# A change to a kernel

A Trainium2 kernel in raw Bass. Each change is traced through the code before it is run; then its result is given, and at the end why.

## The kernel

This version passes the check below. Parts that the changes do not touch are left out, as marked.

~~~python
import concourse.bass as bass
from concourse import mybir
from contextlib import ExitStack
F32 = mybir.dt.float32
BF16 = mybir.dt.bfloat16
F16 = mybir.dt.float16
I32 = mybir.dt.int32
I16 = mybir.dt.int16
ALU = mybir.AluOpType
ACT = mybir.ActivationFunctionType
AX = mybir.AxisListType
N = 3125
NT = 25
NP = 3136
NL = N - 24 * 128
E = 100000
NPC = NP + 12
CH = 128
NC = 782
EP = NC * CH
W = 4
WS = 2
LH = 795
NW = NP // W
NI = NC + NW - 1
NJ = 14
D = 96
# ... lines 28 to 34 stand in the diff
    def __init__(self, sem):
        self.sem, self.n = sem, 0
    def up(self):
        self.n += 1
        return 1
class Kern:
    def __init__(self, nc, ctx):
        self.nc, self.ctx, self.sems = nc, ctx, {}
        self.own = {e: Count(self.S("step_" + e)) for e in "vapg"}
        self.PS = ctx.enter_context(nc.psum_tensor("PS", [128, 4096], F32))
    def S(self, name):
        if name not in self.sems:
            self.sems[name] = self.ctx.enter_context(self.nc.semaphore(name))
        return self.sems[name]
    def bank(self, i, n=1):
        return self.PS[:, 512 * i:512 * (i + n)]
    def sb(self, st, name, shape, dt):
        return st.enter_context(self.nc.sbuf_tensor(name, shape, dt))
def meet(e, K, k):
    e.sem_inc(K.S("meet"), 1)
    e.wait_ge(K.S("meet"), 5 * k)
def bcast_in(ap, n, m):
    return ap.unsqueeze(2).to_broadcast([ap.shape[0], n, m])
def bcast_out(ap, n, m):
    return ap.unsqueeze(1).to_broadcast([ap.shape[0], n, m])
def tiles(g):
    return min(4, NT - 4 * g)
def gsl(d_, g):
    return d_[:, 384 * g:384 * g + 96 * tiles(g)]
def fl(ap):
    return ap.rearrange("p t d -> p (t d)")
GI = 5
SETS = 80
SET = 4 * GI
BLOCK = 6 * SET
SLOTS = NJ * BLOCK
PRESENT = [g for g in range(4 * SETS) if GI * (g // 2) < (LH, NI - LH)[g % 2]]
INDEX = {g: i for i, g in enumerate(PRESENT)}
DEEP = 2
RING = 4
HIGH_AT = {3 if j == 1 else 6 * (j - 1) + 1: j for j in range(1, NJ)}
TURN_AT = {4 if j == 1 else 6 * (j - 1) + 3: j for j in range(1, NJ)}
# ... lines 77 to 86 stand in the diff
def before(g):
    return sum(1 for p in PRESENT if p < g)
def alloc_build(K, st):
    sb = K.sb
    K.iotaM = sb(st, "iotaM", [128, 25 * W], I16)
    K.iotaX = sb(st, "iotaX", [128, 128], I16)
    K.KL = sb(st, "KL", [128, RING, 2, BLOCK, 2], I16)
    K.GS = sb(st, "GS", [128, 2, CH], I32)
    K.GD = sb(st, "GD", [128, 2, CH], I32)
    K.dl = sb(st, "dl", [128, CH], F32)
    K.over = sb(st, "over", [128, CH], F32)
    K.under = sb(st, "under", [128, CH], F32)
    K.hi = sb(st, "hi", [128, 2, CH], I32)
    K.key = sb(st, "key", [128, CH], F32)
    K.va = sb(st, "va", [128, CH], F32)
    K.lo = sb(st, "lo", [128, 2, CH], F32)
    K.wI = [sb(st, "wI%d" % h, [b - a, BLOCK], I32) for h, (a, b) in enumerate(PARTS)]
    K.turnW = sb(st, "turnW", [BLOCK, BLOCK], F32)
    K.bankA = sb(st, "bankA", [7, 4], F32)
    K.ct_at = K.nc.lookup_mloc(K.CT).addr
    K.win = sb(st, "win", [BLOCK, NJ], F32)
    K.cI = sb(st, "cI", [BLOCK, NJ], I32)
    K.i4 = sb(st, "i4", [BLOCK, NJ], F32)
    K.jI = sb(st, "jI", [BLOCK, NJ], I32)
    K.row0 = sb(st, "row0", [1, BLOCK], F32)
    K.col0 = sb(st, "col0", [BLOCK, 1], F32)
    K.zf = sb(st, "zf", [128, 1], F32)
    K.onef = sb(st, "onef", [1, 1], F32)
    K.oneh = sb(st, "oneh", [128, 1], F16)
    K.lw = sb(st, "lw", [128, 7], I32)
    K.le = sb(st, "le", [128, 7], F32)
    K.cc = sb(st, "cc", [128, 7], I32)
    K.oneS = sb(st, "oneS", [128, DEEP, SET, 128], F16)
    K.mov = sb(st, "mov", [128, DEEP, SET, 25 * W], F16)
    K.cs = sb(st, "cs", [128, 4], F32)
    with ExitStack() as st2:
        K.iotaS = sb(st2, "iotaS", [128, SLOTS], I16)
# ... lines 124 to 134 stand in the diff
ZG1, ZG2 = 3500, 10500
ZV = ZG2 + 4500
ZA = ZV + 18500
def build_gpsimd(g, K):
    S, own = K.S, K.own["g"]
    g.iota(K.jI[:, :], [[12 * 4 * GI, NJ]], base=0, channel_multiplier=0).then_inc(S("iota"), 1)
    g.iota(K.cc[:, :], [[128, 7]], base=0, channel_multiplier=1).then_inc(S("iota"), 1)
    g.iota(K.iotaS[:, 0:BLOCK], [[GI, 12], [LH, 2], [1, GI]], base=0, channel_multiplier=0,
           allow_small_or_imprecise_dtypes=True).then_inc(S("iota"), 1)
    g.memset(K.identf[:, :], 0.0).then_inc(own.sem, own.up())
    g.wait_ge(own.sem, own.n)
    g.affine_select(out=K.identf[:, :], in_=K.identf[:, :], compare_op=ALU.not_equal, fill=1.0, base=0,
                    pattern=[[-1, 128]], channel_multiplier=1).then_inc(S("identf"), 1)
    g.wait_ge(S("identf"), 1)
    g.tensor_copy(K.identb[:, :], K.identf[:, :]).then_inc(S("identb"), 1)
    g.iota(K.iotaX[:, :], [[1, 128]], base=0, channel_multiplier=0,
           allow_small_or_imprecise_dtypes=True).then_inc(S("iota"), 1)
    g.iota(K.iotaM[:, :], [[1, 25 * W]], base=1, channel_multiplier=0,
           allow_small_or_imprecise_dtypes=True).then_inc(S("iota"), 1)
    g.iota(K.iotaS[:, BLOCK:SLOTS], [[GI, 12 * (NJ - 1)], [LH, 2], [1, GI]], base=GI * 12, channel_multiplier=0,
           allow_small_or_imprecise_dtypes=True).then_inc(S("iota"), 1)
    def gather(j):
        g.indirect_dma_start(out=K.GS[0:BLOCK, j % 2, :], out_offset=None, in_=K.srcp,
                             in_offset=bass.IndirectOffsetOnAxis(ap=K.cI[:, j:j + 1], axis=0)
                             ).then_inc(S("gs_in%d" % (j % 2)), 16)
        g.indirect_dma_start(out=K.GD[0:BLOCK, j % 2, :], out_offset=None, in_=K.dstp,
                             in_offset=bass.IndirectOffsetOnAxis(ap=K.cI[:, j:j + 1], axis=0)
                             ).then_inc(S("gd_in%d" % (j % 2)), 16)
    def keys(j):
        p = slice(0, BLOCK)
        g.wait_ge(S("gd_in%d" % (j % 2)), 16 * (j // 2 + 1))
        g.tensor_scalar(K.dl[p, :], K.GD[p, j % 2, :], K.win[:, j:j + 1], 1.0, ALU.subtract, ALU.add).then_inc(own.sem, own.up())
        g.wait_ge(own.sem, own.n)
        g.tensor_scalar(K.over[p, :], K.dl[p, :], 1.0, None, ALU.is_ge).then_inc(own.sem, own.up())
        g.tensor_scalar(K.under[p, :], K.dl[p, :], float(W), None, ALU.is_le).then_inc(own.sem, own.up())
        g.wait_ge(S("hi"), j + 1)
        g.tensor_scalar(K.key[p, :], K.hi[p, j % 2, :], 1.0, None, ALU.mult).then_inc(own.sem, own.up())
        g.wait_ge(own.sem, own.n)
        g.tensor_tensor(K.key[p, :], K.dl[p, :], K.key[p, :], ALU.add).then_inc(own.sem, own.up())
        g.tensor_tensor(K.over[p, :], K.over[p, :], K.under[p, :], ALU.mult).then_inc(own.sem, own.up())
        g.wait_ge(own.sem, own.n)
        if j:
            g.wait_ge(S("key_turned"), j)
        g.tensor_tensor(K.va[p, :], K.over[p, :], K.key[p, :], ALU.mult).then_inc(S("key"), 1)
    g.wait_ge(S("slot_w"), 1)
    gather(0)
    g.memset(K.CTf[:, 0:ZG1], 0.0).then_inc(S("zero"), 1)
    keys(0)
    g.wait_ge(S("slot_w"), 2)
    gather(1)
    g.memset(K.CTf[:, ZG1:ZG2], 0.0).then_inc(S("zero"), 1)
    for j in range(1, NJ):
        if j + 1 < NJ:
            if j + 1 == PARTS[2][0]:
                g.wait_ge(S("slot_w"), 3)
            g.wait_ge(S("key"), j)
            g.wait_ge(S("lo"), j)
            gather(j + 1)
        keys(j)
    g.wait_ge(S("key"), NJ)
    g.wait_ge(S("lo"), NJ)
def build_sync(q, K):
    S = K.S
    ends = K.dstp[:, CH - 1:CH]
    q.dma_start(K.lw[:, 0:6], ends[0:768, :].rearrange("(t p) s -> p (t s)", p=128),
                allow_slow_non_contiguous=True).then_inc(S("lw_in"), 16)
# ... lines 201 to 213 stand in the diff
    q.wait_ge(S("gs_out"), 16)
# ... lines 215 to 311 stand in the diff
    step = own.sem
    v.memset(K.lw[:, 6:7], 32000).then_inc(S("lw_set"), 1)
    v.memset(K.zf[:, :], 0.0).then_inc(S("zf"), 1)
    v.memset(K.onef[:, :], 1.0)
    for q in range(4):
        v.memset(K.bankA[:, q:q + 1], float(PSUM_AT + BANK_BYTES * q))
    v.memset(K.oneh[:, :], 1.0).then_inc(step, own.up())
    v.wait_ge(S("iota"), 3)
    v.tensor_scalar(K.row0[:, :], K.iotaS[0:1, 0:BLOCK], float(W), None, ALU.mult).then_inc(step, own.up())
    K.row0_at = own.n
    v.wait_ge(S("item0"), 1)
    v.tensor_copy(K.col0[:, :], K.bank(5)[0:BLOCK, 0:1]).then_inc(step, own.up())
    v.wait_ge(step, own.n)
    v.tensor_scalar(K.i4[:, :], K.jI[:, :], K.col0[:, 0:1], None, ALU.add).then_inc(step, own.up())
    v.wait_ge(S("lw_in"), 32)
    v.tensor_scalar(K.lw[:, :], K.lw[:, :], WS, None, ALU.logical_shift_right).then_inc(step, own.up())
    v.wait_ge(step, own.n)
    v.tensor_scalar(K.le[:, :], K.lw[:, :], float(NW - 1), None, ALU.min).then_inc(step, own.up())
    v.wait_ge(step, own.n)
    v.tensor_tensor(K.le[:, :], K.le[:, :], K.cc[:, :], ALU.add).then_inc(step, own.up())
    v.wait_ge(step, own.n)
    def passes(h, t):
        a, b = PARTS[h]
        v.tensor_scalar(K.past[:, t, 0:BLOCK * (b - a)], K.iotaS[:, BLOCK * a:BLOCK * b], K.le[:, t:t + 1], None, ALU.is_gt
                        ).then_inc(S("past"), 1)
    def slots(h):
        a, b = PARTS[h]
        cols, ps = slice(a, b), K.bank(4)[0:BLOCK, a:b]
        v.wait_ge(S("passed"), h + 1)
        v.scalar_tensor_tensor(out=K.win[:, cols], in0=ps, scalar=-float(W), in1=K.i4[:, cols], op0=ALU.mult, op1=ALU.add
                               ).then_inc(step, own.up())
        v.wait_ge(step, own.n)
        v.tensor_scalar(K.cI[:, cols], ps, float(NC - 1), None, ALU.min).then_inc(S("slot_w"), 1)
    def table(h):
        n = PARTS[h][1] - PARTS[h][0]
        v.wait_ge(S("windows"), h + 1)
        ps = K.bank(4)[0:n, 128:128 + BLOCK].rearrange("r (s q k) -> r s q k", q=4, k=GI)
        words = K.wI[h][:, :].rearrange("r (s w) -> r s w", w=SET)
        v.tensor_scalar(words[:, :, 0:4], ps[:, :, :, 0], float(K.ct_at), None, ALU.add).then_inc(step, own.up())
        banks = K.bankA[0:n, :].unsqueeze(1).unsqueeze(3).to_broadcast([n, BLOCK // SET, 4, GI - 1])
        v.tensor_tensor(words[:, :, 4:SET].rearrange("r s (q k) -> r s q k", q=4), ps[:, :, :, 1:GI], banks, ALU.add
                        ).then_inc(S("reg_set"), 1)
    for t in range(7):
        passes(0, t)
    v.wait_ge(S("identf"), 1)
    ident = K.identf[0:BLOCK, 0:BLOCK]
    v.tensor_scalar(K.turnW[:, :], ident, 2.0, None, ALU.mult).then_inc(step, own.up())
    first = ident[:, 0:BLOCK:GI].unsqueeze(2).to_broadcast([BLOCK, BLOCK // GI, GI - 1])
    v.wait_ge(step, own.n)
    v.tensor_tensor(K.turnW[:, :].rearrange("p (m k) -> p m k", k=GI)[:, :, 1:GI],
                    ident.rearrange("p (m k) -> p m k", k=GI)[:, :, 1:GI], first, ALU.subtract).then_inc(step, own.up())
    v.wait_ge(step, own.n)
    rest = K.turnW[:, :].rearrange("p (m k) -> p m k", k=GI)[:, :, 1:GI]
    v.tensor_scalar(rest, rest, 4.0, None, ALU.mult).then_inc(step, own.up())
    slots(0)
    v.wait_ge(S("iota"), 6)
    v.wait_ge(S("passed"), 1)
    for t in range(7):
        passes(1, t)
    def one_hots(out, iota, key, n):
        v_in = iota.rearrange("p (c two) -> p c two", two=2).unsqueeze(1).to_broadcast([128, SET, n // 2, 2])
        k_in = key.unsqueeze(2).to_broadcast([128, SET, n // 2, 2])
        return v.tensor_tensor(out.rearrange("p e (c two) -> p e c two", two=2), v_in, k_in, ALU.is_equal)
    def high(j):
        p = slice(0, BLOCK)
        v.wait_ge(S("gs_in%d" % (j % 2)), 16 * (j // 2 + 1))
        if j >= 2:
            v.wait_ge(S("key"), j - 1)
            v.wait_ge(S("key_turned"), j - 1)
        v.tensor_scalar(K.hi[p, j % 2, :], K.GS[p, j % 2, :], 7, 2, ALU.logical_shift_right, ALU.logical_shift_left
                        ).then_inc(S("hi"), 1)
        v.wait_ge(S("hi"), j + 1)
        v.scalar_tensor_tensor(out=K.lo[p, j % 2, :], in0=K.hi[p, j % 2, :], scalar=-32.0, in1=K.GS[p, j % 2, :],
                               op0=ALU.mult, op1=ALU.add).then_inc(S("lo"), 1)
    high(0)
    slots(1)
    v.memset(K.CTf[:, ZG2:ZV], 0.0).then_inc(S("zero"), 1)
    table(0)
    soft = softmax_pieces(v, K)
    for s in range(SETS):
        j, o = s // 6, SET * (s % 6)
        v.wait_ge(S("items"), j + 1)
        if s >= DEEP:
            v.wait_ge(S("counted"), before(4 * (s - DEEP) + 4))
        one_hots(K.oneS[:, s % DEEP, :, :], K.iotaX[:, :], K.KL[:, j % RING, 1, o:o + SET, :], 128)
        one_hots(K.mov[:, s % DEEP, :, :], K.iotaM[:, :], K.KL[:, j % RING, 0, o:o + SET, :], 25 * W).then_inc(S("one_hot"), 1)
        if s == 0:
            table(1)
        if s in HIGH_AT:
            high(HIGH_AT[s])
        for t in PAST_AT.get(s, ()):
            passes(2, t)
# ... lines 404 to 410 stand in the diff
            next(soft)
    v.wait_ge(step, own.n)
def load_windows(K, e, ety, s, rest):
    j, o = s // 6, SET * (s % 6)
    h = 0 if j == 0 else 1 if j < PARTS[2][0] else 2
    r = j - PARTS[h][0]
    e.wait_ge(K.S("reg_set"), h + 1)
    top = K.ct_at + 2 * W * (NW - 3)
    _, vals = K.nc.values_load_multi_w_load_instructions(
        K.wI[h][r:r + 1, o:o + (SET if rest else 4)], engines=[ety], min_val=K.ct_at, max_val=PSUM_AT + 4 * BANK_BYTES,
        skip_runtime_bounds_check_because="addresses made from a window's first destination by the staircase")
    starts = [(x.with_bounds(min_val=K.ct_at, max_val=top, guaranteed_mod_val=0, out_of_modulus=2) - K.ct_at) // 2
              for x in vals[0:4]]
    inside = [[(x.with_bounds(min_val=PSUM_AT + BANK_BYTES * q, max_val=PSUM_AT + BANK_BYTES * q + 4 * REL_MAX,
                              guaranteed_mod_val=0, out_of_modulus=4) - PSUM_AT) // 4
               for x in vals[4 + (GI - 1) * q:4 + (GI - 1) * (q + 1)]] for q in range(4 if rest else 0)]
    return starts, inside
def build_tensor(t, K):
    S, bank = K.S, K.bank
    t.wait_ge(K.own["v"].sem, K.row0_at)
    t.matmul(bank(5)[0:BLOCK, 0:1], K.row0[:, :], K.onef[:, :], start=True, stop=True).then_inc(S("item0"), 1)
    def sums(h):
        a, b = PARTS[h]
        for j in range(a, b):
            for t_ in range(7):
                if j == a:
                    t.wait_ge(S("past"), 7 * h + t_ + 1)
                m = t.matmul(bank(4)[0:BLOCK, j:j + 1], K.past[:, t_, BLOCK * (j - a):BLOCK * (j - a + 1)], K.oneh[:, :],
                             start=(t_ == 0), stop=(t_ == 6))
        m.then_inc(S("passed"), 1)
    def windows(h):
        a, b = PARTS[h]
        t.wait_ge(S("slot_w"), h + 1)
        if h:
            t.wait_ge(S("reg_set"), h)
        t.matmul(bank(4)[0:b - a, 128:128 + BLOCK], K.win[:, a:b], K.turnW[:, :], start=True, stop=True
                 ).then_inc(S("windows"), 1)
    def turn_items(j):
        t.wait_ge(S("key"), j + 1)
        if j:
            t.wait_ge(S("items"), j)
        t.transpose(bank(6)[:, 0:BLOCK], K.va[0:BLOCK, :], K.identf[0:BLOCK, 0:BLOCK])
        t.wait_ge(S("lo"), j + 1)
        t.transpose(bank(6)[:, BLOCK:2 * BLOCK], K.lo[0:BLOCK, j % 2, :], K.identf[0:BLOCK, 0:BLOCK]
                    ).then_inc(S("key_turned"), 1)
    def soft_turn(n, back):
        t.wait_ge(S("scan_v"), 2 * n + back + 1)
        if not back:
# ... lines 459 to 466 stand in the diff
    turn_items(0)
    windows(1)
    t.wait_ge(S("identb"), 1)
    t.wait_ge(S("zero"), 5)
    for g in PRESENT:
        s, o = g // 4, GI * (g % 4)
        if g % 4 == 0:
            starts = inside = to = None
            starts, inside = load_windows(K, t, mybir.EngineType.PE, s, True)
            t.wait_ge(S("one_hot"), s + 1)
        ps = bank(g % 4)[:, 0:25 * GI * W].rearrange("p (a c) -> p a c", a=25)
        for k in range(GI):
            to = ps[:, :, 0:W] if k == 0 else bass.AP(K.PS, inside[g % 4][k - 1], [[4096, 128], [GI * W, 25], [1, W]])
            t.matmul(to, K.oneS[:, s % DEEP, o + k, :], K.mov[:, s % DEEP, o + k, :].rearrange("p (a w) -> p a w", a=25),
                     start=(k == 0), stop=False, skip_group_check=True)
        if g >= 2:
            t.wait_ge(S("placed"), INDEX[g - 2] + 1)
        t.matmul(ps, K.identb[:, :], K.CT[:, :, bass.ds(starts[g % 4], GI * W)], start=False, stop=True, skip_group_check=True
                 ).then_inc(S("counted"), 1)
        if g == PRESENT[-1] or g // 4 != PRESENT[INDEX[g] + 1] // 4:
            if s == SUM_AT:
                sums(2)
            if s == SLOTS_AT:
                windows(2)
            if s in TURN_AT:
                turn_items(TURN_AT[s])
            if SOFT_AT.get(s) in SOFT_TURN:
                soft_turn(*SOFT_TURN[SOFT_AT[s]])
    t.wait_ge(S("counted"), len(PRESENT))
def build_scalar(a, K):
    S = K.S
    def keep_items(j):
        a.wait_ge(S("key_turned"), j + 1)
        if j >= RING:
            a.wait_ge(S("one_hot"), 6 * (j - RING) + 6)
        a.activation(K.KL[:, j % RING, :, :, :].rearrange("p k i two -> p (k i) two"),
                     bcast_in(K.bank(6)[:, 0:2 * BLOCK], 2 * BLOCK, 2), ACT.Copy).then_inc(S("items"), 1)
    a.wait_ge(S("zf"), 1)
    a.activation(K.CTf[:, ZV:ZA], K.zf[:, 0:1].to_broadcast([128, ZA - ZV]), ACT.Copy).then_inc(S("zero"), 1)
    keep_items(0)
    a.activation(K.CTf[:, ZA:ZT], K.zf[:, 0:1].to_broadcast([128, ZT - ZA]), ACT.Copy).then_inc(S("zero"), 1)
    a.wait_ge(S("zero"), 5)
    for i, g in enumerate(PRESENT):
        s = g // 4
        if g % 4 == 0:
            starts, _ = load_windows(K, a, mybir.EngineType.Activation, s, False)
        a.wait_ge(S("counted"), i + 1)
        a.activation(K.CT[:, :, bass.ds(starts[g % 4], GI * W)],
                     K.bank(g % 4)[:, 0:25 * GI * W].rearrange("p (a c) -> p a c", a=25), ACT.Copy).then_inc(S("placed"), 1)
# ... lines 516 to 524 stand in the diff
    sb = K.sb
    K.X = sb(st, "X", [128, NT, D], F32)
    K.hb = sb(st, "hb", [128, NT, D], F32)
    K.hTb = sb(st, "hTb", [96, 2, 512], F32)
    K.wr = sb(st, "wr", [96, 2, 96], F32)
    K.wsq = sb(st, "wsq", [96, 2, 96], F32)
    K.wqk = sb(st, "wqk", [96, 2, 24, 4], F32)
    K.ones96 = sb(st, "ones96", [96, 128], F32)
    K.wv4 = sb(st, "wv4", [96, 96], F32)
    K.sc = sb(st, "sc", [128, 4, 2], F32)
    K.QH = sb(st, "QH", [96, 2, 2, 2, 512], F16)
    K.RD = sb(st, "RD", [128, 2, 512], F32)
    K.ones32 = sb(st, "ones32", [128, 32], F16)
    K.sel = sb(st, "sel", [128, 1], F32)
def width(b):
    return min(512, NP - 512 * b)
X_IN = ((0, 4), (4, 12), (12, NT))
def qk_bank(b, n):
    return ((1, 2), (7, 4))[b % 2][n]
def proj_gpsimd(g, K):
    S, own = K.S, K.own["g"]
    g.memset(K.tri[:, :], 1.0).then_inc(own.sem, own.up())
    g.wait_ge(own.sem, own.n)
    g.affine_select(out=K.tri[:, :], in_=K.tri[:, :], compare_op=ALU.is_ge, fill=0.0,
                    base=0, pattern=[[1, 128]], channel_multiplier=-1).then_inc(S("tri"), 1)
    g.wait_ge(S("tri"), 1)
    g.wait_ge(S("last_edge"), 1)
def proj_sync(q, K):
    S = K.S
    def x_in(i, a, b):
        q.dma_start(K.X[:, a:b, :], K.x[128 * a:128 * b, :].rearrange("(t p) d -> p t d", p=128)
                    ).then_inc(S("x_in%d" % i), 16)
    x_in(0, *X_IN[0])
    for n, w in enumerate((K.qW, K.kW)):
        q.dma_start(K.wr[:, n, :], w).then_inc(S("w_in"), 16)
    x_in(1, *X_IN[1])
    x_in(2, X_IN[2][0], NT - 1)
    q.wait_ge(S("x_pad"), 1)
    q.dma_start(K.X[0:NL, NT - 1, :], K.x[3072:N, :]).then_inc(S("x_in2"), 16)
    q.dma_start(K.wv4[:, :], K.vW).then_inc(S("wv4_in"), 16)
    q.dma_start(K.WL[0:96, 0, :], K.Wv).then_inc(S("wl_in"), 16)
    q.dma_start(K.WL[0:96, 1, :], K.W2).then_inc(S("wl_in"), 16)
    q.dma_start(K.WL[96:97, 0, :], K.bv.rearrange("(o d) -> o d", o=1)).then_inc(S("wl_in"), 16)
    q.dma_start(K.WL[96:97, 1, :], K.b2.rearrange("(o d) -> o d", o=1)).then_inc(S("wl_in"), 16)
    def store(to, b, n, i):
# ... lines 570 to 572 left out
    for b in range(7):
# ... lines 574 to 579 left out
        if b in (0, 4):
            lo, hi = (0, 12) if b == 0 else (12, NT)
            q.wait_ge(S("x1"), 3 if b == 0 else 7)
            q.dma_start(K.x1_d[:, 96 * lo:96 * hi], fl(K.X[:, lo:hi, :])).then_inc(S("x1_out"), 16)
# ... lines 584 to 586 left out
def proj_vector(v, K):
    S, own = K.S, K.own["v"]
    step = own.sem
    v.memset(K.X[:, NT - 1, :], 0.0).then_inc(S("x_pad"), 1)
# ... lines 591 to 593 left out
    v.tensor_reduce(K.sel[:, :], K.identf[:, 0:128:32], AX.X, ALU.add).then_inc(S("deg_set"), 1)
# ... lines 595 to 597 left out
    bits = [sc[:, i, :].bitcast(I32) for i in range(4)]
    def stats(i):
        v.wait_ge(S("x_in%d" % i), 32 if i == 2 else 16)
        for t in range(*X_IN[i]):
            v.bn_stats(K.bns[:, t, :], K.X[:, t, :]).then_inc(step, own.up())
# ... lines 603 to 608 left out
    def norm(b):
        sl = slice(4 * b, 4 * b + tiles(b))
        for t in range(4 * b, 4 * b + tiles(b)):
            c = v.tensor_scalar(K.hb[:, t, :], K.X[:, t, :], K.mv[:, t, 0:1], K.rs[:, 2, t:t + 1], ALU.subtract, ALU.mult)
        c.then_inc(S("h0"), 1)
        v.wait_ge(S("h0"), b + 1)
        v.scalar_tensor_tensor(out=K.X[:, sl, :], in0=K.hb[:, sl, :], scalar=0.0, in1=K.X[:, sl, :], op0=ALU.max, op1=ALU.add
                               ).then_inc(S("x1"), 1)
    def scales():
        v.wait_ge(S("w_norm"), 1)
        v.tensor_reduce(sc[:, 0, :], K.bank(3)[:, 0:192].rearrange("p (n c) -> p n c", n=2), AX.X, ALU.max
# ... lines 620 to 623 left out
        v.reciprocal(sc[:, 1, :], sc[:, 0, :]).then_inc(step, own.up())
# ... lines 625 to 638 left out
        v.reciprocal(K.unsc, sc[:, 0, 0:1]).then_inc(step, own.up())
# ... lines 640 to 644 left out
    def last_edges():
# ... lines 646 to 649 left out
        v.memset(K.msk[:, :], 1.0).then_inc(step, own.up())
        v.wait_ge(step, own.n)
        v.tensor_tensor_scan(pf[:, 2, :], K.msk[:, :], pf[:, 1, :], 0.0, ALU.mult, ALU.add).then_inc(step, own.up())
        v.wait_ge(step, own.n)
        v.tensor_tensor(pf[:, 2, :], pf[:, 2, :], pf[:, 1, :], ALU.subtract).then_inc(step, own.up())
# ... lines 655 to 657 left out
        v.tensor_scalar(pf[:, 2, :], pf[:, 2, :], 1.0, 0.0, ALU.subtract, ALU.max).then_inc(step, own.up())
        v.wait_ge(step, own.n)
        v.tensor_copy(K.endI[:, :], pf[:, 2, :]).then_inc(S("last_edge"), 1)
        v.tensor_scalar(K.msk[:, :], K.degd, 0.0, None, ALU.is_gt).then_inc(step, own.up())
    def low(b):
        wb = width(b)
        for n in range(2):
            v.wait_ge(S("q_high"), 2 * b + n + 1)
            v.tensor_tensor(K.QH[:, b % 2, n, 1, 0:wb], K.bank(qk_bank(b, n))[0:96, 0:wb], K.QH[:, b % 2, n, 0, 0:wb],
                            ALU.subtract).then_inc(S("q_low"), 1)
# ... lines 668 to 675 left out
    v.reciprocal(K.rs[:, 2, :], K.rs[:, 1, :]).then_inc(step, own.up())
# ... lines 677 to 689 left out
def proj_scalar(a, K):
    S = K.S
    def rows(b):
# ... lines 693 to 713 left out
    rows(0)
    rows(1)
    rows(2)
    a.wait_ge(S("ln0_var"), 1)
    a.activation(K.rs[:, 1, :], K.rs[:, 0, :], ACT.Sqrt).then_inc(S("ln0_std"), 1)
    rows(3)
    rows(4)
    rows(5)
    h_copy(0)
    rows(6)
# ... lines 724 to 730 left out
    a.activation(K.small[:, 140:141], K.identf[:, 0:1], ACT.Exp)
def proj_tensor(t, K):
    S, bank = K.S, K.bank
    def turn(b):
# ... lines 735 to 739 left out
        for i in range(tiles(b)):
            m = t.transpose(bank((0, 3)[b % 2])[0:96, 128 * i:128 * i + 128], K.hb[:, 4 * b + i, :], K.identf[:, :])
# ... lines 742 to 803 left out
    sb = K.sb
    K.Eb = sb(st, "Eb", [128, NE_, 4, 512], F32)
    K.accS = sb(st, "accS", [128, 512], F32)
    K.xb = sb(st, "xb", [128, 1, 4, D], F32)
    K.rec = K.small[:, 104:136].rearrange("p (k c) -> p k c", k=2)
    K.Qb = sb(st, "Qb", [96, 2, 4, 512], F16)
    K.Kb = sb(st, "Kb", [96, NK, 4, 128], F16)
    K.cntv = [K.bank(5).bitcast(F16)[:, 0:512], K.bank(6).bitcast(F16)[:, 0:512]]
    K.accT = K.accS[:, 0:384].rearrange("p (i c) -> p i c", c=24)
# ... lines 813 to 815 left out
def q_pieces(b):
    c, end = 128 * B0[b], min(128 * (B0[b] + BN[b]), NP)
    while c < end:
        w = min(end, 512 * (c // 512) + 512) - c
        yield c, w
        c += w
def q_loaded(b):
    return 16 * sum(len(list(q_pieces(i))) for i in range(b % 2, b + 1, 2))
def attn_gpsimd(g, K):
    S = K.S
# ... lines 826 to 837 left out
def gamma(g, K, t):
    i = sum(t >= b for a, b in X_IN)
    g.indirect_dma_start(out=K.gG[:, t:t + 1], out_offset=None, in_=K.gs_d,
# ... lines 841 to 843 left out
    S = K.S
# ... lines 845 to 882 left out
def attn_tensor(p, K):
    S, bank = K.S, K.bank
# ... lines 885 to 912 left out
    def turn_sums(b):
# ... lines 914 to 916 left out
        for i in range(BN[b]):
            m = p.transpose(bank(7)[:, 128 * i:128 * i + 128], K.accS[:, 128 * i:128 * i + 128], K.identf[:, :])
# ... lines 919 to 936 left out
def attn_scalar(a, K):
    S = K.S
    a.wait_ge(S("attn_set"), 1)
    for it in range(len(ITS)):
        b, t, wb, na, r = dims(it)
        for k in range(2):
# ... lines 943 to 947 left out
            a.activation(e, ps, ACT.Exp, scale=K.unsc[0:r, :]).then_inc(S("score_exp"), 1)
    a.wait_ge(S("score_exp"), 2 * len(ITS))
    a.activation(K.small[:, 140:141], K.identf[:, 0:1], ACT.Sqrt)
def attn_vector(v, K):
    S, own = K.S, K.own["v"]
    step = own.sem
# ... lines 954 to 972 left out
    def add_result(b):
# ... lines 974 to 979 left out
        v.reciprocal(K.rec[:, 1, 0:k], K.rec[:, 0, 0:k]).then_inc(step, own.up())
# ... lines 981 to 999 left out
    sb = K.sb
    K.A = sb(st, "A", [128, NT, D], F32)
    K.H0 = sb(st, "hs0", [128, 3 * NT * D // 2], F32)
    K.HP = [K.H0[:, 0:NT * D].bitcast(F16).rearrange("p (t k d) -> p t k d", k=2, d=D), sb(st, "hs1", [128, NT, 2, D], F16)]
    K.tops = sb(st, "tops", [128, NG + 1], F32)
    K.peak = sb(st, "peak", [128, 2], F32)
    K.rise = sb(st, "rise", [1, 8], F32)
    K.up = sb(st, "up", [128, 2, 2], F32)
    K.row1 = sb(st, "row1", [1, 128], F32)
    K.TR = sb(st, "TR", [128, 4, D], F32)
    K.SG = sb(st, "SG", [128, 2, 4, D], F32)
    K.B = sb(st, "B", [128, NT, D], F32)
    K.ndis = K.small[:, 25:75].rearrange("p (k t) -> p k t", k=2)
    H0 = K.H0
    off = 2 * NT * D // 2
    K.HT = H0[0:97, off:off + 512]
# ... lines 1016 to 1020 left out
    K.GC = carve(4 * 297, 97).rearrange("p (k c) -> p k c", k=4)
    K.FW = carve(3 * 99, 96).rearrange("p (k c) -> p k c", k=3)
    K.WR = carve(2 * 96, 96).rearrange("p (k c) -> p k c", k=2)
    K.WT = carve(3 * 97, 96).rearrange("p (k c) -> p k c", k=3)
    K.AB = carve(3, 97)
    K.TG = carve(2 * 2 * 384).rearrange("p (k s t d) -> p k s t d", k=2, s=2, d=D)
# ... lines 1027 to 1037 left out
    S = K.S
# ... lines 1039 to 1064 left out
    S = K.S
# ... lines 1066 to 1071 left out
def prop_tensor(p, K):
    S, bank = K.S, K.bank
    def linear(c, src, n):
# ... lines 1075 to 1077 left out
        for i in range(n):
            m = p.transpose(bank(6)[0:96, 128 * i:128 * i + 128], src[:, i, :], K.identf[:, :])
# ... lines 1080 to 1117 left out
    def weights(m):
        if 1 <= m <= NPAIR:
# ... lines 1120 to 1123 left out
            p.transpose(bank(6)[0:96, 0:96], K.WR[:, n % 2, :], K.identf[0:96, 0:96]).then_inc(S("w_turned"), 1)
# ... lines 1125 to 1150 left out
    def turn_peaks(k):
        p.wait_ge(S("peaks"), k)
        for i in range(2 if k == 1 else 1):
            m = p.transpose(bank(6)[0:1, 128 * i:128 * i + 128], K.peak[:, i:i + 1], K.identf[:, :])
# ... lines 1155 to 1171 left out
    S = K.S
# ... lines 1173 to 1190 left out
    a.activation(K.rs[:, 1, :], K.rs[:, 0, :], ACT.Sqrt).then_inc(S("deg_std"), 1)
    for t in range(NT + 5):
        if t in L2_AT:
            kind, g = L2_AT[t]
            if kind == "mm":
                lin_copy(NG + g, tiles(g))
            elif kind == "add":
                std("ln3", g + 1, g % 2, g)
    for m in range(1, NPAIR + 2):
        if m <= NPAIR:
            n = m - 1
            a.wait_ge(S("w_turned"), n + 1)
            if n >= 3:
                a.wait_ge(S("w_joined"), n - 2)
            a.activation(K.WT[:, n % 3, 0:96], K.bank(6)[0:96, 0:96], ACT.Copy).then_inc(S("wt_kept"), 1)
        if m >= 2:
            n = m - 2
            i, k = PAIRS[n]
            r = 97 if k == 0 else 96
            a.wait_ge(S("w_joined"), n + 1)
            a.activation(K.GC[0:r, k, 99 * i:99 * i + 99], K.bank(7)[0:r, 0:99], ACT.Copy).then_inc(S("gc_kept"), 1)
def prop_vector(v, K):
    S, own = K.S, K.own["v"]
    step = own.sem
    A, B, SG, TR, dis = K.A, K.B, K.SG, K.TR, K.dis
    pf = K.rs
    v.memset(K.row1[:, :], 1.0)
    v.memset(K.HT[96:97, :], 1.0).then_inc(S("lin_set"), 1)
    def degrees():
        v.wait_ge(S("src_deg"), 1)
        v.tensor_reduce(K.degs, K.bank(FIRST - 1)[:, 0:NT * SRC_W].rearrange("p (a w) -> p a w", w=SRC_W), AX.X, ALU.add
                        ).then_inc(S("src_kept"), 1)
        v.wait_ge(S("src_kept"), 1)
        v.wait_ge(S("h2"), 7)
        v.tensor_scalar(pf[:, 0, :], K.degs, 1.0, None, ALU.max).then_inc(S("deg_max"), 1)
        v.wait_ge(S("deg_std"), 1)
        v.reciprocal(pf[:, 2, :], pf[:, 1, :])
        v.tensor_scalar(pf[:, 0, :], K.degs, 0.0, None, ALU.is_gt).then_inc(step, own.up())
        v.wait_ge(step, own.n)
        v.tensor_tensor(dis, pf[:, 2, :], pf[:, 0, :], ALU.mult).then_inc(step, own.up())
        v.wait_ge(step, own.n)
        v.tensor_tensor(pf[:, 0, :], dis, K.degd, ALU.mult).then_inc(step, own.up())
        v.tensor_reduce(K.peak[:, 1:2], dis, AX.X, ALU.max).then_inc(step, own.up())
        v.wait_ge(step, own.n)
        v.tensor_reduce(K.peak[:, 0:1], pf[:, 0, :], AX.X, ALU.max).then_inc(S("peaks"), 1)
# ... lines 1236 to 1242 stand in the diff
        for i in range(n):
            v.bn_stats(K.bns[:, o + i, :], src[:, i, :]).then_inc(step, own.up())
        v.wait_ge(step, own.n)
        for i in range(n):
            v.bn_aggr(K.mv[:, o + i, :], K.bns[:, o + i, :]).then_inc(step, own.up())
        v.wait_ge(step, own.n)
        v.tensor_scalar(K.rs[:, 0, o:o + n], K.mv[:, o:o + n, 1], 1e-5, None, ALU.add).then_inc(S(var), 1)
    def ln_apply(src, dst, g, slot):
        n, o = tiles(g), 4 * slot
        v.reciprocal(K.rs[:, 2, o:o + n], K.rs[:, 1, o:o + n]).then_inc(step, own.up())
        v.wait_ge(step, own.n)
        for i in range(n):
            v.tensor_scalar(dst[:, i, :], src[:, i, :], K.mv[:, o + i, 0:1], K.rs[:, 2, o + i:o + i + 1],
                            ALU.subtract, ALU.mult).then_inc(step, own.up())
        v.wait_ge(step, own.n)
        return v.tensor_scalar(dst[:, 0:n, :], dst[:, 0:n, :], 0.0, None, ALU.max)
    def split(src, k, g):
        n = tiles(g)
        up = UP if k < 2 else K.up[:, k - 2, 0:1]
        o = [K.HP[k % 2][:, 4 * g:4 * g + n, i, :] for i in range(2)]
        v.tensor_scalar(o[0], src, up, None, ALU.mult).then_inc(step, own.up())
        v.wait_ge(step, own.n)
        v.scalar_tensor_tensor(out=o[1], in0=src, scalar=up, in1=o[0], op0=ALU.mult, op1=ALU.subtract
                               ).then_inc(S("split_" + FIRST_KEYS[k]), 1)
        v.wait_ge(S("split_" + FIRST_KEYS[k]), g + 1)
    def xs(g):
        return B[:, 4 * g:4 * g + tiles(g), :]
    def l1_a(g):
        if 4 * g in (a for a, b in X_IN):
            i = [a for a, b in X_IN].index(4 * g)
            v.wait_ge(S("x_in%d" % i), 48 if i == 2 else 32)
        ln_stats(xs(g), g, g % 2, "ln1_var")
    def l1_b(g):
        if g >= 2:
            v.wait_ge(S("lin_made"), g - 1)
        v.wait_ge(S("ln1_std"), g + 1)
        ln_apply(xs(g), SG[:, g % 2, :, :], g, g % 2).then_inc(S("h1"), 1)
    def l1_c(g):
        n = tiles(g)
        ps = K.bank(7)[:, 0:96 * n].rearrange("p (t d) -> p t d", d=D)
        if 4 * g in (a for a, b in X_IN):
            gamma_sums([a for a, b in X_IN].index(4 * g))
        v.wait_ge(S("lin_made"), g + 1)
        v.wait_ge(step, own.n)
        v.scalar_tensor_tensor(out=TR[:, 0:n, :], in0=ps, scalar=0.0, in1=bcast_in(K.S1[:, 4 * g:4 * g + n], n, D),
# ... lines 1288 to 1307 left out
    def prop_out(dst, k, t):
        r = min(128, NP - 128 * t)
        v.wait_ge(S("propped"), 25 * k + t + 1)
        v.tensor_reduce(dst[0:r, :], K.bank(t % FIRST)[0:r, 0:2 * D].rearrange("p (k d) -> p d k", d=D), AX.X, ALU.add
# ... lines 1312 to 1353 left out
    def first_term(g):
# ... lines 1355 to 1360 left out
        v.tensor_reduce(K.tops[:, g:g + 1], SG[:, g % 2, 0:n, :].rearrange("p t d -> p (t d)"), AX.X, ALU.min).then_inc(step, own.up())
        split(SG[:, g % 2, 0:n, :], 2, g)
    def peak_row(k):
        r, bits = K.rise, K.rise[:, :].bitcast(I32)
        v.wait_ge(S("peaks_turned"), k)
        if k == 1:
            v.tensor_reduce(r[:, 0:2], K.bank(6)[0:1, 0:256].rearrange("p (k c) -> p k c", k=2), AX.X, ALU.max
# ... lines 1368 to 1372 left out
        else:
            v.tensor_reduce(r[:, 3:4], K.bank(6)[0:1, 0:128], AX.X, ALU.min).then_inc(step, own.up())
# ... lines 1375 to 1387 left out
        v.tensor_scalar(bits[:, 7:8], bits[:, 3:4], 14.0, None, ALU.subtract).then_inc(step, own.up())
# ... lines 1389 to 1394 left out
    def later_term(k, out, g):
# ... lines 1396 to 1401 left out
        c = v.tensor_tensor(out[:, sl, :], SG[:, s, 0:n, :], out[:, sl, :], ALU.subtract)
# ... lines 1403 to 1418 left out
    v.tensor_reduce(K.peak[:, 0:1], K.tops[:, 0:NG], AX.X, ALU.min).then_inc(S("peaks"), 1)
# ... lines 1420 to 1442 left out
def nodes(g):
    return slice(128 * MIX[g][0], min(128 * sum(MIX[g]), N))
# ... lines 1445 to 1450 left out
    K.O5 = carve(NT * 297).rearrange("p (t c) -> p t c", c=297)
    K.TT = carve(3 * 512, 97).rearrange("p (s c) -> p s c", s=3)
    K.LG = carve(NT * 3).rearrange("p (t c) -> p t c", c=3)
    K.LM = carve(NT)
    K.PR = carve(2 * 4 * D).rearrange("p (k t c) -> p k t c", k=2, t=4)
    K.HH = carve(NT * D).rearrange("p (t c) -> p t c", c=D)
    K.X3 = carve(NT * D).rearrange("p (t c) -> p t c", c=D)
    K.HC = carve(128 * NT, 96)
    K.BS = carve(len(MIX) * 6, 96).rearrange("p (g c) -> p g c", c=6)
    K.MV = carve(8, 96)
    K.GB = carve(2, 96)
    K.warm = carve(1)
def last_sync(q, K):
    S = K.S
    q.wait_ge(S("propped"), 100)
    for i, src in enumerate((K.gamma, K.beta)):
        q.dma_start(K.GB[:, i:i + 1], src.rearrange("(d o) -> d o", o=1)).then_inc(S("gb_in"), 16)
# ... lines 1468 to 1480 left out
    S = K.S
# ... lines 1482 to 1488 left out
def last_tensor(p, K):
    S, bank = K.S, K.bank
    def turn(t):
# ... lines 1492 to 1498 left out
        for k, src in enumerate((K.TG[:, 0, g % 2, t % 4, :], K.TG[:, 1, g % 2, t % 4, :], K.A[:, t, :], K.B[:, t, :])):
            m = p.transpose(bank((1, 2, 0)[s])[0:96, 128 * k:128 * k + 128], src, K.identf[:, :])
# ... lines 1501 to 1515 left out
    def columns(g):
# ... lines 1517 to 1520 left out
        for i in range(n):
            m = p.transpose(bank((5, 7)[g % 2])[0:96, 128 * i:128 * i + 128], K.HH[:, a + i, :], K.identf[:, :])
        m.then_inc(S("columns"), 1)
    def back(g):
# ... lines 1525 to 1531 left out
        for i in range(n):
            m = p.transpose(bank((0, 1, 2, 3, 4, 6, 0)[g])[:, 96 * i:96 * i + 96], K.HC[:, 128 * (a + i):128 * (a + i) + 128],
                            K.identf[0:96, 0:96])
# ... lines 1535 to 1546 left out
def last_scalar(a, K):
    S = K.S
# ... lines 1549 to 1559 left out
    def exponentials(g):
# ... lines 1561 to 1563 left out
        a.activation(lg, lg, ACT.Exp).then_inc(S("scale_exp"), 1)
    a.activation(K.warm, K.identf[:, 0:1], ACT.Exp)
# ... lines 1566 to 1574 left out
    a.activation(K.warm, K.identf[:, 0:1], ACT.Sqrt)
# ... lines 1576 to 1584 left out
def last_vector(v, K):
    S, own = K.S, K.own["v"]
    step = own.sem
# ... lines 1588 to 1590 left out
    def mix(g):
# ... lines 1592 to 1595 left out
        v.tensor_reduce(lg, Ov[:, sl, :, 96:99].rearrange("p t i c -> p t c i"), AX.X, ALU.add).then_inc(step, own.up())
        v.wait_ge(step, own.n)
        v.tensor_reduce(lm, lg, AX.X, ALU.max).then_inc(step, own.up())
        v.wait_ge(step, own.n)
        v.tensor_tensor(lg, lg, bcast_in(lm, n, 3), ALU.subtract).then_inc(S("less_top"), 1)
        v.wait_ge(S("scale_exp"), g + 1)
        v.tensor_reduce(lm, lg, AX.X, ALU.add).then_inc(step, own.up())
        v.wait_ge(step, own.n)
        v.reciprocal(lm, lm).then_inc(step, own.up())
# ... lines 1605 to 1636 left out
    v.reciprocal(MV[:, 7:8], MV[:, 3:4]).then_inc(step, own.up())
# ... lines 1638 to 1647 left out
def gnn_kernel(nc, x, srcp, dstp, ewp, qW, kW, vW, Wv, bv, W2, b2, w2, bb2, w3, bb3, w4, bb4,
               attn_w, attn_b, fus_w, fus_b, gamma, beta, out):
    with ExitStack() as ctx:
        K = Kern(nc, ctx)
        K.x, K.srcp, K.dstp, K.ewp, K.qW, K.kW, K.vW = x, srcp, dstp, ewp, qW, kW, vW
        K.Wv, K.bv, K.W2, K.b2, K.w2, K.bb2, K.w3, K.bb3, K.w4, K.bb4 = Wv, bv, W2, b2, w2, bb2, w3, bb3, w4, bb4
        K.attn_w, K.attn_b, K.fus_w, K.fus_b, K.gamma, K.beta, K.out = attn_w, attn_b, fus_w, fus_b, gamma, beta, out
        def dram(name, *shape, dt=F32):
            return nc.dram_tensor(name, shape, dt, kind="Internal").ap()
        K.gs_d = dram("gs_d", EP, 1)
        K.x1_d, K.t0_d, K.t1_d, K.x3_d = (dram(n + "_d", 128, NT * D) for n in ("x1", "t0", "t1", "x3"))
        K.qd, K.kd = dram("qd", 7, 4, 24, 4, 512, dt=F16), dram("kd", 7, 4, 24, 4, 512, dt=F16)
        K.CT = K.sb(ctx, "CT", [128, NT, NPC], F16)
        K.identb = K.sb(ctx, "identb", [128, 128], F16)
        K.identf = K.sb(ctx, "identf", [128, 128], F32)
        K.small = K.sb(ctx, "small", [128, 160], F32)
        K.degs, K.degd, K.S1, K.dis = (K.small[:, 25 * i:25 * i + 25] for i in range(4))
        K.endI = K.degs.bitcast(I32)
        K.of = K.small[:, 102:103]
        K.unsc = K.small[:, 103:104]
        with ExitStack() as st:
            alloc_build(K, st)
        K.gG = K.sb(ctx, "gG", [128, NT], F32)
        K.msk = K.sb(ctx, "msk", [128, NT], F32)
        K.bns = K.sb(ctx, "bns", [128, NT, 6], F32)
        K.mv = K.sb(ctx, "mv", [128, NT, 2], F32)
        K.WL = K.sb(ctx, "WL", [97, 2, D], F32)
        K.rs = K.sb(ctx, "rs", [128, 3, NT], F32)
# ... lines 1676 to 1735 left out
_ARGS = ["x", "src", "dst", "edge_weight", "L0_gnn_qW", "L0_gnn_kW", "L0_gnn_vW", "L1_gnn_Wv", "L1_gnn_bv",
         "L2_gnn_W", "L2_gnn_b", "L3_gnn_w2", "L3_gnn_b2", "L3_gnn_w3", "L3_gnn_b3", "L3_gnn_w4", "L3_gnn_b4",
         "L3_gnn_attn_w", "L3_gnn_attn_b", "L3_gnn_fus_w", "L3_gnn_fus_b", "L3_gnn_bn_gamma", "L3_gnn_bn_beta"]
def kernel(**inputs):
# ... lines 1740 to 1745 left out
    for name in _ARGS:
# ... lines 1747 to 1749 left out
        if name in ("src", "dst", "edge_weight"):
            pad = _np.full((EP - E,), 4095 if name == "dst" else 0, a.dtype)
# ... lines 1752 to 1760 left out
~~~

## The check

Each version is built for the chip and then run in the instruction-level simulator with its race detector on. The run must end, and the outputs must be finite and agree with the reference within bounds. A version can fail by a data race, a semaphore race, a deadlock, NaN or inf, wrong values, a read of memory that it has not written, or a refusal by the build. The simulator fills memory that was never written with NaN and refuses most reads of bytes that still belong to an earlier tile.

## Change 1, to the kernel above

~~~diff
--- before.py
+++ after.py
@@ -28,7 +28,7 @@
 J = EP // 128
 NG = 7
 FIRST = 6
-BIG = 3.0e38
+BIG = 1.0e38
 EHI = 22026.465794806718
 ELO = 4.5399929762484854e-05
 class Count:
@@ -77,10 +77,10 @@
 PARTS = ((0, 1), (1, 8), (8, NJ))
 PAST_AT = {0: (0, 1, 2, 3), 1: (4, 5, 6)}
 SUM_AT, SLOTS_AT, TABLE_AT = 2, 5, 7
-SOFT_GAPS = (1, 1, 1, 3, 3, 1, 1, 1, 3, 3, 1, 3, 1, 3, 3, 1, 1, 1, 3, 3, 1, 1, 1, 1, 3, 3, 1)
-SOFT_AT = {16 + sum(SOFT_GAPS[:k]): k for k in range(len(SOFT_GAPS))}
-SOFT_TURN = {3: (0, 0), 4: (0, 1), 8: (1, 0), 9: (1, 1), 13: (2, 0), 14: (2, 1), 18: (3, 0), 19: (3, 1), 24: (4, 0),
-             25: (4, 1)}
+SOFT_GAPS = (1, 1, 1, 3, 3, 1, 1, 1, 3, 1, 3, 3, 1)
+SOFT_AT = {18 + sum(SOFT_GAPS[:k]): k for k in range(len(SOFT_GAPS))}
+SOFT_TURN = {3: (0, 0), 4: (0, 1), 10: (1, 0), 11: (1, 1)}
+SOFT_EXP = 8
 PSUM_AT = 0x2000000
 BANK_BYTES = 2048
 REL_MAX = (GI - 1) * W
@@ -124,11 +124,9 @@
         K.past = sb(st2, "past", [128, 7, 7 * BLOCK], F16)
     K.wv = sb(st, "wv", [128, J], F32)
     K.sp = sb(st, "sp", [128, J], BF16)
-    K.sn = sb(st, "sn", [128, J], BF16)
     K.A1 = sb(st, "A1", [128, J], F32)
     K.A2 = sb(st, "A2", [128, J], F32)
     K.A3 = sb(st, "A3", [128, J], F32)
-    K.ie = sb(st, "ie", [128, J], BF16)
     K.rows = sb(st, "rows", [1, 400], F32)
     K.CTf = K.CT[:, :, :].rearrange("p a d -> p (a d)").bitcast(F32)
 ZT = NT * NPC // 2
@@ -201,13 +199,11 @@
     q.wait_ge(S("lw_set"), 1)
     q.dma_start(K.lw[0:NC - 1 - 768, 6:7], ends[768:NC - 1, :], allow_slow_non_contiguous=True).then_inc(S("lw_in"), 16)
     dflat = K.dstp.rearrange("c s -> (c s)")
-    dc, dn, prev = K.A1[:, :].bitcast(I32), K.A2[:, :].bitcast(I32), K.A3[:, :].bitcast(I32)
-    q.wait_ge(S("soft_pad"), 2)
+    dc, prev = K.A1[:, :].bitcast(I32), K.A3[:, :].bitcast(I32)
+    q.wait_ge(S("soft_pad"), 1)
     q.dma_start(dc[:, :], dflat.rearrange("(p j) -> p j", p=128)).then_inc(S("edges_in"), 16)
     q.dma_start(prev[1:128, :], dflat[J - 1:J - 1 + 127 * J].rearrange("(p j) -> p j", p=127)).then_inc(S("edges_in"), 16)
     q.dma_start(prev[0:1, 1:J], dflat[0:J - 1].rearrange("(p j) -> p j", p=1)).then_inc(S("edges_in"), 16)
-    q.dma_start(dn[0:127, :], dflat[1:1 + 127 * J].rearrange("(p j) -> p j", p=127)).then_inc(S("edges_in"), 16)
-    q.dma_start(dn[127:128, 0:J - 1], dflat[127 * J + 1:EP].rearrange("(p j) -> p j", p=1)).then_inc(S("edges_in"), 16)
     q.dma_start(K.wv[:, :], K.ewp.rearrange("(p j) -> p j", p=128)).then_inc(S("edges_in"), 16)
     q.wait_ge(S("soft_done"), 1)
     q.dma_start(K.gs_d.rearrange("(p j) o -> p (j o)", p=128), K.A2[:, :]).then_inc(S("gs_out"), 16)
@@ -215,97 +211,60 @@
 def softmax_pieces(v, K):
     S, own = K.S, K.own["v"]
     step = own.sem
-    dc, dn, prev = K.A1[:, :].bitcast(I32), K.A2[:, :].bitcast(I32), K.A3[:, :].bitcast(I32)
-    wv, sp, sn, A1, A2, A3, ie, cs, rows = K.wv, K.sp, K.sn, K.A1, K.A2, K.A3, K.ie, K.cs, K.rows
-    def turned(t, rev):
-        return t[:, ::-1] if rev else t[:, :]
-    def scan_a(d0, data, op0, op1, neutral, rev):
-        v.wait_ge(step, own.n)
-        v.tensor_tensor_scan(turned(A2, rev), turned(d0, rev), turned(data, rev), neutral, op0, op1).then_inc(step, own.up())
-    def scan_b(d0, rev):
-        end = 0 if rev else J - 1
-        v.tensor_reduce(cs[:, 1:2], d0[:, :], AX.X, ALU.min)
-        v.wait_ge(step, own.n)
-        v.tensor_copy(cs[:, 0:1], A2[:, end:end + 1]).then_inc(S("scan_v"), 1)
-    def scan_c(n, op0, op1, neutral, rev):
+    dc, prev = K.A1[:, :].bitcast(I32), K.A3[:, :].bitcast(I32)
+    wv, sp, A1, A2, A3, cs, rows = K.wv, K.sp, K.A1, K.A2, K.A3, K.cs, K.rows
+    def scan(d0, data, op0, op1, start):
+        v.wait_ge(step, own.n)
+        return v.tensor_tensor_scan(A2[:, :], d0[:, :], data[:, :], start, op0, op1)
+    def row_scan(n, op0, op1, neutral):
         v.wait_ge(S("scan_p"), 2 * n + 1)
         v.tensor_copy(rows[:, 0:256], K.bank(7)[0:1, 0:256]).then_inc(step, own.up())
         v.memset(rows[:, 256:386], neutral).then_inc(step, own.up())
         v.wait_ge(step, own.n)
-        if rev:
-            v.tensor_tensor_scan(rows[:, 256:384][:, ::-1], rows[:, 128:256][:, ::-1], rows[:, 0:128][:, ::-1],
-                                 neutral, op0, op1).then_inc(S("scan_v"), 1)
-        else:
-            v.tensor_tensor_scan(rows[:, 257:385], rows[:, 128:256], rows[:, 0:128], neutral, op0, op1
-                                 ).then_inc(S("scan_v"), 1)
-    def scan_e(n, d0, data, op0, op1, rev):
+        v.tensor_tensor_scan(rows[:, 257:385], rows[:, 128:256], rows[:, 0:128], neutral, op0, op1
+                             ).then_inc(S("scan_v"), 1)
+    def carry(n):
         v.wait_ge(S("scan_p"), 2 * n + 2)
         v.tensor_copy(cs[:, 2:3], K.bank(7)[:, 256:257]).then_inc(step, own.up())
-        v.wait_ge(step, own.n)
-        return v.tensor_tensor_scan(turned(A2, rev), turned(d0, rev), turned(data, rev), cs[:, 2:3], op0, op1)
-    v.wait_ge(S("edges_in"), 6 * 16)
+    v.wait_ge(S("edges_in"), 4 * 16)
     v.tensor_tensor(sp[:, :], dc, prev, ALU.is_equal).then_inc(step, own.up())
-    v.tensor_tensor(sn[:, :], dc, dn, ALU.is_equal).then_inc(step, own.up())
     yield
     v.wait_ge(step, own.n)
-    v.tensor_scalar(ie[:, :], sn[:, :], -1.0, 1.0, ALU.mult, ALU.add).then_inc(step, own.up())
     v.tensor_scalar(A1[:, :], sp[:, :], 1.0, BIG, ALU.subtract, ALU.mult).then_inc(step, own.up())
     yield
-    scan_a(A1, wv, ALU.add, ALU.max, -BIG, False)
+    scan(A1, wv, ALU.add, ALU.max, -BIG).then_inc(step, own.up())
     yield
-    scan_b(A1, False)
+    v.tensor_reduce(cs[:, 1:2], A1[:, :], AX.X, ALU.min).then_inc(step, own.up())
+    v.wait_ge(step, own.n)
+    v.tensor_copy(cs[:, 0:1], A2[:, J - 1:J]).then_inc(S("scan_v"), 1)
     yield
-    scan_c(0, ALU.add, ALU.max, -BIG, False)
+    row_scan(0, ALU.add, ALU.max, -BIG)
     yield
-    scan_e(0, A1, wv, ALU.add, ALU.max, False).then_inc(step, own.up())
+    carry(0)
+    scan(A1, wv, ALU.add, ALU.max, cs[:, 2:3]).then_inc(step, own.up())
     yield
     v.wait_ge(step, own.n)
-    v.tensor_tensor(A3[:, :], A2[:, :], ie[:, :], ALU.mult).then_inc(step, own.up())
+    v.tensor_tensor(A3[:, 1:J], A1[:, 1:J], A2[:, 0:J - 1], ALU.add).then_inc(step, own.up())
+    v.tensor_tensor(A3[:, 0:1], A1[:, 0:1], cs[:, 2:3], ALU.add).then_inc(step, own.up())
     yield
-    scan_a(sn, A3, ALU.mult, ALU.add, 0.0, True)
+    v.wait_ge(step, own.n)
+    v.tensor_tensor(A3[:, :], A3[:, :], A2[:, :], ALU.subtract).then_inc(S("less_max"), 1)
+    v.scalar_tensor_tensor(out=cs[:, 1:2], in0=cs[:, 1:2], scalar=cs[:, 2:3], in1=A2[:, J - 1:J],
+                           op0=ALU.add, op1=ALU.subtract).then_inc(S("less_max"), 1)
     yield
-    scan_b(sn, True)
-    yield
-    scan_c(1, ALU.mult, ALU.add, 0.0, True)
-    yield
-    scan_e(1, sn, A3, ALU.mult, ALU.add, True).then_inc(step, own.up())
-    yield
-    v.wait_ge(step, own.n)
     v.tensor_tensor(A1[:, :], wv[:, :], A2[:, :], ALU.subtract).then_inc(S("less_max"), 1)
     yield
-    v.wait_ge(S("edge_exp"), 1)
-    scan_a(sp, wv, ALU.mult, ALU.add, 0.0, False)
+    v.wait_ge(S("less_max"), 3)
+    v.wait_ge(S("edge_exp"), 3)
+    scan(A3, A1, ALU.mult, ALU.add, 0.0).then_inc(step, own.up())
     yield
-    scan_b(sp, False)
+    v.wait_ge(step, own.n)
+    v.tensor_copy(cs[:, 0:1], A2[:, J - 1:J]).then_inc(S("scan_v"), 1)
     yield
-    scan_c(2, ALU.mult, ALU.add, 0.0, False)
+    row_scan(1, ALU.mult, ALU.add, 0.0)
     yield
-    scan_e(2, sp, wv, ALU.mult, ALU.add, False).then_inc(step, own.up())
-    yield
-    v.wait_ge(step, own.n)
-    v.tensor_tensor(A3[:, :], A2[:, :], ie[:, :], ALU.mult).then_inc(step, own.up())
-    yield
-    scan_a(sn, A3, ALU.mult, ALU.add, 0.0, True)
-    yield
-    scan_b(sn, True)
-    yield
-    scan_c(3, ALU.mult, ALU.add, 0.0, True)
-    yield
-    scan_e(3, sn, A3, ALU.mult, ALU.add, True).then_inc(step, own.up())
-    yield
-    v.wait_ge(step, own.n)
-    v.reciprocal(A1[:, :], A2[:, :]).then_inc(step, own.up())
-    yield
-    v.wait_ge(step, own.n)
-    v.tensor_tensor(A3[:, :], wv[:, :], A1[:, :], ALU.mult).then_inc(step, own.up())
-    yield
-    scan_a(sp, A3, ALU.mult, ALU.add, 0.0, False)
-    yield
-    scan_b(sp, False)
-    yield
-    scan_c(4, ALU.mult, ALU.add, 0.0, False)
-    yield
-    scan_e(4, sp, A3, ALU.mult, ALU.add, False).then_inc(S("soft_done"), 1)
+    carry(1)
+    scan(A3, A1, ALU.mult, ALU.add, cs[:, 2:3]).then_inc(S("soft_done"), 1)
     yield
 def build_vector(v, K):
     S, own = K.S, K.own["v"]
@@ -404,7 +363,6 @@
         if s == SLOTS_AT:
             slots(2)
             v.memset(K.A3[:, 0:1].bitcast(I32), -1).then_inc(S("soft_pad"), 1)
-            v.memset(K.A2[:, J - 1:J].bitcast(I32), 9000).then_inc(S("soft_pad"), 1)
         if s == TABLE_AT:
             table(2)
         if s in SOFT_AT:
@@ -459,8 +417,7 @@
             t.transpose(bank(7)[0:1, 0:128], K.cs[:, 0:1], K.identf[:, :])
             t.transpose(bank(7)[0:1, 128:256], K.cs[:, 1:2], K.identf[:, :]).then_inc(S("scan_p"), 1)
         else:
-            src = K.rows[:, 257:385] if n in (1, 3) else K.rows[:, 256:384]
-            t.transpose(bank(7)[:, 256:257], src, K.identf[0:1, 0:1]).then_inc(S("scan_p"), 1)
+            t.transpose(bank(7)[:, 256:257], K.rows[:, 256:384], K.identf[0:1, 0:1]).then_inc(S("scan_p"), 1)
     sums(0)
     windows(0)
     sums(1)
@@ -516,9 +473,11 @@
         if g == PRESENT[-1] or s != PRESENT[i + 1] // 4:
             if s in TURN_AT:
                 keep_items(TURN_AT[s])
-            if SOFT_AT.get(s) == 11:
-                a.wait_ge(S("less_max"), 1)
-                a.activation(K.wv[:, :], K.A1[:, :], ACT.Exp).then_inc(S("edge_exp"), 1)
+            if SOFT_AT.get(s) == SOFT_EXP:
+                a.wait_ge(S("less_max"), 3)
+                a.activation(K.A3[:, :], K.A3[:, :], ACT.Exp).then_inc(S("edge_exp"), 1)
+                a.activation(K.cs[:, 1:2], K.cs[:, 1:2], ACT.Exp).then_inc(S("edge_exp"), 1)
+                a.activation(K.A1[:, :], K.A1[:, :], ACT.Exp).then_inc(S("edge_exp"), 1)
     a.wait_ge(S("placed"), len(PRESENT))
 TOP = float(2 ** 24)
 def alloc_proj(K, st):
@@ -1236,7 +1195,11 @@
     def gamma_sums(i):
         a, b = X_IN[i]
         v.wait_ge(S("gamma_in%d" % i), 16 * (b - a))
-        v.tensor_tensor(K.S1[:, a:b], K.gG[:, a:b], K.msk[:, a:b], ALU.mult).then_inc(step, own.up())
+        v.reciprocal(K.S1[:, a:b], K.gG[:, a:b]).then_inc(step, own.up())
+        v.wait_ge(step, own.n)
+        v.tensor_tensor(K.S1[:, a:b], K.S1[:, a:b], K.gG[:, a:b], ALU.mult).then_inc(step, own.up())
+        v.wait_ge(step, own.n)
+        v.tensor_tensor(K.S1[:, a:b], K.S1[:, a:b], K.msk[:, a:b], ALU.mult).then_inc(step, own.up())
     def ln_stats(src, g, slot, var):
         n, o = tiles(g), 4 * slot
         v.wait_ge(step, own.n)
~~~

### Trace

1. Hunks in order.
   - `BIG` goes from 3.0e38 to 1.0e38.
   - `SOFT_GAPS`, `SOFT_AT` and `SOFT_TURN` are rewritten for 13 pieces, and `SOFT_EXP = 8` is new.
   - Buffers `sn` and `ie` go, so `A1`, `A2`, `A3` and `rows` move lower in SBUF.
   - Sync: `soft_pad` target 2→1, two loads into `A2` dropped, so four `edges_in` DMAs remain.
   - `softmax_pieces`: five scans become two (`cs`, `rows`, bank 7, `scan_v`, `scan_p`, `less_max`, `edge_exp`, `soft_done`).
   - Vector: the memset of `A2[:, J - 1:J]` goes.
   - PE: the back transpose always reads `rows[:, 256:384]`.
   - ScalarE: three in-place Exps on `A3`, `cs[:, 1:2]` and `A1`.
   - `gamma_sums`: `S1` becomes reciprocal × `gG` × `msk`.

2. Schedule. Yields in the new generator: sp 0, A1 1, scan 2, cs copy 3, `row_scan(0)` 4, carry 5, A3 parts 6, subtract 7, A1 8, scan 9, copy 10, `row_scan(1)` 11, final scan 12. That is 13, matching 13 gaps. The sets are 18, 19, 20, 21, 24, 27, 28, 29, 30, 33, 34, 37, 40, all below 80. `next(soft)` is called 13 times and each call stops at a yield, so StopIteration cannot occur.

3. Do the transpose counts match? `soft_turn` waits `2 * n + back + 1`, hence 1, 2, 3, 4 at pieces 3, 4, 10, 11. The `scan_v` increments come from the piece 3 copy, `row_scan(0)`, the piece 10 copy and `row_scan(1)`, in that order. Vector waits `scan_p` 1 at s=24, 2 at s=27, 3 at s=37 and 4 at s=40. PE raises them at s=21, 24, 34 and 37. Each count has its producer.

4. Can the stalls form a cycle? At s=21 PE first runs `turn_items(4)`, which needs `hi` and `lo` from vector at s=19, then waits for `scan_v` 1 from vector s=21. Vector at s=21 needs only `counted` through set 19, and `items` 4, from earlier sets. At s=24 vector needs `counted` through set 22, reached once PE has left s=21. ScalarE at the end of s=30 waits for `less_max` 3, from vector pieces 7 and 8 at s=29 and s=30; vector s=30 needs counts through set 28 only. Vector at s=33 wants `edge_exp` 3, which ScalarE gives before its set 31. No cycle appears.

5. DMA inputs. The remaining loads are `dc`, `prev[1:128]`, `prev[0:1, 1:J]` and `wv`: 4 × 16 = 64, equal to `v.wait_ge(S("edges_in"), 4 * 16)`. The full total means every load landed. `prev[0, 0]` comes from the `A3[:, 0:1]` memset, the sole `soft_pad` increment left, and the other partitions' column 0 is overwritten after the wait. Every byte read by `is_equal` is written.

6. Do the moved buffers hit live `past` or `iotaS` bytes? Using J=782, the new offsets are about wv 0, sp 3128, A1 4692, A2 7820, A3 10948, rows 14076. They overlie `iotaS` (3360 B) and `past` (11760 B). `slots(2)` waits `passed` 3 before the pad memset; PE's last sums follow every `past` pass, which also ends the `iotaS` reads. The DMAs wait for `soft_pad`. `A2` loses its DMA writer, but its first access is now the piece 2 scan's write, and no piece reads it earlier. The two removed allocations only free space.

7. Arithmetic of the maximum. `A1` is 0 within a segment and -1e38 at a start. The worst sum is -1e38 + -1e38 = -2e38, finite in fp32 (the old 3e38 would have overflowed in `A3`). Partition 0's carry is `rows[256]` = -BIG, so its first output is max(-2e38, w) = w. For partition p, `rows[256+p]` is the state after p-1 partitions, so 256:384 is the right slice for forward scans.

8. Arithmetic of the sum. `A3` becomes m_prev - m, or about -1e38 at a start (about -2e38 at the first one, in partition 0), and Exp gives a decay in [0,1]. `A1` = w - m gives at most 1. `cs[:, 1]` is min(A1) + carry - m_last: with no start the per-column decays telescope to exactly this, and with a start it is about -1e38 or -2e38, giving 0. The Trainium skill's activation tables page says the engine uses a saturation cubic outside the binades and gives 0 for -Inf; for a hugely negative finite input the same low limit is expected. Then `row_scan(1, mult, add)` combines partitions correctly and the final `A2` is the running sum of exp(w - m).

9. Same-engine hazards. The vector page says DRAIN does not make read-after-write safe, so each read needs a wait.
   - Piece 3: the reduce increments `step`, is waited for, and only then does the copy raise `scan_v`, so PE sees both columns.
   - `carry` increments `step` and `scan` opens with `v.wait_ge(step, own.n)`.
   - Piece 6 waits for the scan; piece 7 waits for both `A3` writes and for the last read of old `A1`.
   - Piece 8 overwrites `A1` after that.
   - Piece 9 waits `less_max` 3 before rewriting `A2`, closing the reads of `A2` by the subtracts.
   - Piece 12's `cs[:, 2:3]` write follows the same wait; its `A2` write follows `scan_p` 4, which rests on the piece 10 copy through `scan_v`.

10. ScalarE's Exps: might one read a half-finished operand? `less_max` has exactly three increments, all from vector, and the wait is for 3. Vector takes `edge_exp` only at 3 of 3, so no subset meets it. PE's second read of `cs[:, 1:2]` follows `scan_v` 3, raised after vector's `edge_exp` wait. The first PE read of that column was finished at `scan_p` 1, before vector rewrote it.

11. Bank 7. PE writes columns 0:256 after `scan_v` 1 and 3, and column 256 after 2 and 4. Vector copies out only after the matching `scan_p`, and each next PE write depends on a vector increment issued after a wait on that copy. No simultaneous access is found.

12. Does the reciprocal meet zero? Each running sum includes a term equal to 1 for its maximum, so `gG` is about 1 or greater at every edge, pads included; nodes without edges gather some edge's value and `msk` clears them. The old code delivered a sum of normalised weights, about 1; the new product is also about 1. Each in-place `S1` step is preceded by a `step` wait, and `l1_c` waits `step` before using `S1`. The gather's own lines are partly left out, but it writes `gG[:, t:t+1]` over all partitions.

13. Operand rules. `scalar_tensor_tensor` with [128,1] SBUF inputs starting at partition 0 is ordinary; the identical-start operands avoid the quadrant hazard. Remaining uses of `sn`, `ie` or `BIG` in omitted lines cannot be inspected; both buffers lived only in the build stage's softmax.

14. Weighing: no fault was met. The riskiest new access is the in-place Exp of `A3`, `A1` and `cs[:, 1:2]` between two vector phases; `a.wait_ge(S("less_max"), 3)` and `v.wait_ge(S("edge_exp"), 3)` close it. The forecast is that the version should pass.

Verdict before the run: it passes the check (chance of passing: 88 in 100).

### Result

The version passed the check. It also gave the right result on a Trainium2 chip.

## Why change 1 passed

A near version produced NaN or inf:

~~~text
NonfiniteError: A3 has 1 nonfinite elements, 0.0009990409207161126%
~~~

From that version to this one:

~~~diff
--- before.py
+++ after.py
@@ -29,5 +29,5 @@
 NG = 7
 FIRST = 6
-BIG = 3.0e38
+BIG = 1.0e38
 EHI = 22026.465794806718
 ELO = 4.5399929762484854e-05
~~~

The riskiest place is the start-of-sequence decay in partition 0. `prev[0, 0]` is -1, so `sp` there is 0 and `A1` holds -BIG. `row_scan(0, ALU.add, ALU.max, -BIG)` leaves -BIG in `rows[:, 256]`, which reaches partition 0 as `cs[0, 2]`. The new line `v.tensor_tensor(A3[:, 0:1], A1[:, 0:1], cs[:, 2:3], ALU.add)` stores their sum.

With `BIG = 1.0e38` the sum is -2e38, inside the fp32 range (about 3.4e38). With 3.0e38 it is -6e38, so -inf. The near version reports exactly one bad element of `A3`: 1 of 128 × 782 = 100096 is 0.000999%, as printed. Element (0, 0) is the likely one. Other partitions carry a finite running maximum, and columns from 1 on add at most one -BIG to a finite maximum.

`cs[0, 1]`, formed from `min(A1)` plus the same carry, would overflow too by the same arithmetic; the message does not show it.

The kernel before the change used 3.0e38 safely because that sum arose only inside a scan whose `ALU.max` with the weight kept the stored result finite, and `A3` there held `A2` times `ie`. The rule is fp32 range arithmetic on the code's constants, confirmed by the message.

The trace in hindsight. The forecast was right. Step 7 decided it: it bounds the sum at -2e38 and notes that "the old 3e38 would have overflowed in `A3`". One slip there: "`rows[256+p]` is the state after p-1 partitions". `rows[:, 257:385]` receives the scan, so `rows[256+p]` is the state after p partitions (0 to p-1); the slice is still right.

Step 8 also credits the wrong page: the activation tables page gives the saturation cubics and says only that -Inf has a special result, while the value 0 for Exp of -Inf stands on the page "ScalarE: Activation LUTs". Step 8 guessed that Exp of a hugely negative finite input gives 0; the simulator pass and the right result on the chip support that for these inputs. Step 12's gather and step 13's remaining uses of `sn` and `ie` rested on left-out lines; the build settles the names. Step 14 ranked the in-place Exps as riskiest, above the change to `BIG`.

To carry over. When a rewritten segmented scan stores sums of its sentinel that previously existed only inside a max, add up the worst number of sentinels in one stored element, including the first partition's neutral carry, and compare with the fp32 limit.
